# Rebalancing the chunk-sum columns among TensorE, VectorE and ScalarE in the group-norm statistics pass, with a new layout of the discarded-output scratch

A Trainium2 kernel in raw Bass, reviewed for correctness before it was run.

## The reference

~~~python
import numpy as np
import jax
import jax.numpy as jnp
def _softmax(x, axis=-1):
    return jax.nn.softmax(x, axis=axis)
def _gelu(x):
    return jax.nn.gelu(x, approximate=True)
def _silu(x):
    return jax.nn.silu(x)
def _sigmoid(x):
    return jax.nn.sigmoid(x)
def _layernorm(x, axis=-1, eps=1e-5):
    m = jnp.mean(x, axis=axis, keepdims=True)
    v = jnp.var(x, axis=axis, keepdims=True)
    return (x - m) / jnp.sqrt(v + eps)
def _scatter_add(tgt, idx, src, axis=0):
    return tgt.at[idx].add(src)
def _segment_sum(src, seg, n):
    return jax.ops.segment_sum(src, seg, n)
kernel_name = 'mk_conv_preact_d1_conv_nchw64_bc1bca'
def setup_inputs(seed: int = 0):
    np.random.seed(seed)
    _w = jnp.asarray
    def _rec_inputs():
        import jax
        import jax.numpy as jnp
        _gk = jax.random.key(seed)
        x = -7.109e-05 + 0.9999 * jax.random.normal(jax.random.fold_in(_gk, 1), (16, 64, 256, 256), jnp.float32)
        return x
    x = _rec_inputs()
    def _L0_conv_setup():
        import jax, jax.numpy as jnp
        import numpy as np
        EPS = 1e-08
        QMAX = 127.0
        def _act_quant(x):
            xc = jnp.clip(x, -8.0, 8.0)
            s = jnp.maximum(jnp.max(jnp.abs(jax.lax.stop_gradient(xc))), EPS) / QMAX
            x_int = jnp.clip(jnp.round(xc / s), -QMAX, QMAX)
            return xc + jax.lax.stop_gradient(x_int * s - xc)
        def _weight_quant(w):
            s = jnp.maximum(jnp.mean(jnp.abs(w), axis=(1, 2, 3), keepdims=True), EPS)
            w_q = jnp.clip(jnp.round(w / s), -1.0, 1.0)
            return w + jax.lax.stop_gradient(w_q * s - w)
        key = jax.random.key(seed)
        k1, k2 = jax.random.split(key)
        x = jax.random.normal(k1, (16, 64, 256, 256), dtype=jnp.float32)
        w = jax.random.normal(k2, (64, 64, 1, 1), dtype=jnp.float32) * np.sqrt(2.0 / 64.0)
        return {'x': x, 'weight': w}
    _L0_conv_all = _L0_conv_setup()
    _L0_conv_in = {k: v for k, v in _L0_conv_all.items() if k in ('weight', )}
    del _L0_conv_all
    return {
        "x": x,
        "L0_conv_weight": _L0_conv_in["weight"],
    }
def reference(x, L0_conv_weight):
    import jax
    import jax.numpy as jnp
    def _L0_conv_ref(x, weight):
        import jax, jax.numpy as jnp
        import numpy as np
        EPS = 1e-08
        QMAX = 127.0
        def _act_quant(x):
            xc = jnp.clip(x, -8.0, 8.0)
            s = jnp.maximum(jnp.max(jnp.abs(jax.lax.stop_gradient(xc))), EPS) / QMAX
            x_int = jnp.clip(jnp.round(xc / s), -QMAX, QMAX)
            return xc + jax.lax.stop_gradient(x_int * s - xc)
        def _weight_quant(w):
            s = jnp.maximum(jnp.mean(jnp.abs(w), axis=(1, 2, 3), keepdims=True), EPS)
            w_q = jnp.clip(jnp.round(w / s), -1.0, 1.0)
            return w + jax.lax.stop_gradient(w_q * s - w)
        xq = _act_quant(x)
        wq = _weight_quant(weight)
        return jax.lax.conv_general_dilated(xq, wq, window_strides=(1, 1), padding=((0, 0), (0, 0)), lhs_dilation=(1, 1), rhs_dilation=(1, 1), dimension_numbers=('NCHW', 'OIHW', 'NCHW'), feature_group_count=1)
    def _gn(v, G=32, eps=1e-5):
        B_, C_, H_, W_ = v.shape
        g = v.reshape(B_, G, C_ // G, H_, W_)
        m = jnp.mean(g, axis=(2, 3, 4), keepdims=True)
        s = jnp.var(g, axis=(2, 3, 4), keepdims=True)
        return ((g - m) / jnp.sqrt(s + eps)).reshape(v.shape)
    def _ln_c(v, eps=1e-6):
        m = jnp.mean(v, axis=1, keepdims=True)
        s = jnp.var(v, axis=1, keepdims=True)
        return (v - m) / jnp.sqrt(s + eps)
    def _ln_t(v, eps=1e-5):
        m = jnp.mean(v, axis=-1, keepdims=True)
        s = jnp.var(v, axis=-1, keepdims=True)
        return (v - m) / jnp.sqrt(s + eps)
    def _to_tokens(v):
        B_, C_, H_, W_ = v.shape
        return v.reshape(B_, C_, H_ * W_).transpose(0, 2, 1)
    def _from_tokens(t, like):
        B_, C_, H_, W_ = like.shape
        return t.transpose(0, 2, 1).reshape(B_, C_, H_, W_)
    x = x + _L0_conv_ref(_gn(x), L0_conv_weight)
    return x
_drawn_inputs = setup_inputs
def setup_inputs(seed=0):
    import zlib
    import numpy as np
    out = dict(_drawn_inputs(seed))
    spreads = {}
    factors = {}
    for name, (base, spread) in spreads.items():
        noise = np.random.default_rng([zlib.crc32(name.encode()), seed]).standard_normal(out[name].shape)
        drawn = base * np.exp(spread * noise) if base else spread * noise
        out[name] = jnp.asarray(drawn.astype(out[name].dtype))
    for name, factor in factors.items():
        out[name] = (out[name] * factor).astype(out[name].dtype)
    return out
~~~

## The kernel before

This version passed the check below.

~~~python
from contextlib import ExitStack
import concourse.bass as bass
from concourse import mybir
ALU = mybir.AluOpType
ACT = mybir.ActivationFunctionType
AX_X = mybir.AxisListType.X
F32 = mybir.dt.float32
BF16 = mybir.dt.bfloat16
P = 128
COLS = 4096
HALF = COLS // 2
KEPT = 4
RING1 = 7
RING2 = 8
SLOTS = RING1 + KEPT
TURN = 2 * RING1
BANK = 512
R = 8
GROUPS_NORM = 32
GN_EPS = 1e-5
QUANT_EPS = 1e-8
QMAX = 127.0
CLIP = 8.0
ROUND = 1.5 * 2**23
SUM_DVE = BANK
def preact_quant_conv_kernel(nc: bass.Bass, x: bass.AP, weight: bass.AP, out: bass.AP):
    B, C, H, W = x.shape
    PIX = H * W
    CO = weight.shape[0]
    assert CO == C and 2 * C == P
    CH_G = C // GROUPS_NORM
    group_size = CH_G * PIX
    Q = P // R
    CLASSES = R // CH_G
    GP = P // CLASSES
    CHUNKS = B * C // R
    TILES = B * C // P
    TC = PIX // COLS
    SHORT = (PIX - KEPT * COLS) // Q
    TURNS = (CHUNKS - TC) // TURN
    SHIFT = (-(CHUNKS - RING1)) % RING1
    EARLY = SLOTS + KEPT
    assert PIX // Q == COLS and TC * R == P and TILES * TC == CHUNKS
    assert TC + TURNS * TURN == CHUNKS and TURNS == 2 * KEPT and EARLY < TC and TC == 2 * RING2
    def sum_split(cols):
        by_pe = {COLS: 5 * BANK, SHORT: 4 * BANK}[cols]
        return by_pe, cols - by_pe - SUM_DVE
    x_2d = x.rearrange("b c h w -> (b c) (h w)")
    x_first = x_2d[0:P, KEPT * COLS:PIX].rearrange("(k r) (q f) -> k q r f", r=R, q=Q)
    x_groups = x_2d.rearrange("(k r) (q f) -> k q r f", r=R, q=Q)
    x_rows = x_2d.rearrange("(t p) (c f) -> t c p f", p=P, f=COLS)
    out_rows = out.rearrange("b c h w -> (b c) (h w)").rearrange("(t p) (c f) -> t c p f", p=P, f=COLS)
    w_rows = weight.rearrange("o i a b -> o (i a b)")
    with ExitStack() as ctx:
        def sb(name, shape, dt=F32):
            return ctx.enter_context(nc.sbuf_tensor(name, shape, dt))
        def sem(name):
            return ctx.enter_context(nc.semaphore(name))
        ring = sb("ring", [P, SLOTS, COLS])
        halves = ring[:, :, :].rearrange("p s (h f) -> p (s h) f", h=2)
        levels = sb("levels", [P, 2, HALF])
        ints = sb("ints", [P, 2, HALF], BF16)
        kept_squares = levels[:, 0, :]
        act_junk = [ints[:, 0, b * 1024:(b + 1) * 1024] for b in range(2)]
        dve_junk = [ints[:, 1, b * SUM_DVE:(b + 1) * SUM_DVE] for b in range(2)]
        pair_junk = ints[:, 1, :]
        act_sums = sb("act_sums", [P, 2])
        dve_sums = sb("dve_sums", [P, 2])
        kept_sums = sb("kept_sums", [P, KEPT])
        kept_sq_sums = sb("kept_sq_sums", [P, 2 * KEPT])
        kept_sq_maxs = sb("kept_sq_maxs", [P, 2 * KEPT])
        kept_row = sb("kept_row", [P, 4])
        kept_table = sb("kept_table", [P, TC])
        group_stats = sb("group_stats", [P, 2, CHUNKS])
        square_sums = sb("square_sums", [P, CHUNKS])
        square_maxs = sb("square_maxs", [P, CHUNKS])
        largest = sb("largest", [P, 1])
        peak = sb("peak", [1, 2])
        amax = sb("amax", [P, 8])
        row_stats = sb("row_stats", [P, 2, TILES])
        act_affine = sb("act_affine", [P, 2, TILES])
        tile_affine = sb("tile_affine", [P, 2, 2, 1])
        out_scale = sb("out_scale", [P, 1])
        w_small = sb("w_small", [P, 4])
        w_lhsT = sb("w_lhsT", [P, P], BF16)
        ident = sb("ident", [P, P])
        neg_mean_of = sb("neg_mean_of", [P, P])
        ones_row = sb("ones_row", [1, P])
        own_chunk = sb("own_chunk", [P, TC])
        bench, taken = levels[:, 1, :], [0]
        def small(cols):
            taken[0] += cols
            assert taken[0] <= HALF
            return bench[:, taken[0] - cols:taken[0]]
        w_wide = small(P)
        w_below = small(P)
        w_tern = small(P // 2).bitcast(BF16)
        ident_bf = small(P // 2).bitcast(BF16)
        class_at = small(Q * CLASSES)
        in_class = small(CLASSES)
        var_eps = small(CHUNKS)
        std = small(CHUNKS)
        work = small(2 * CHUNKS).rearrange("p (s n) -> p s n", s=2)
        by_row = small(2 * CHUNKS).rearrange("p (s t k) -> p s t k", s=2, t=TILES)
        kept_work = small(TC)
        product = ctx.enter_context(nc.psum_tensor("product", [P, 2, HALF], F32))
        banks = product[:, :, :].rearrange("p h (b n) -> p (h b) n", n=BANK)
        parts_ps = [banks[:, b, 0:SUM_DVE] for b in range(2)]
        means_ps = [banks[:, 2 + b, 0:1] for b in range(2)]
        w_ps = banks[:, 4, 0:P]
        var_ps = banks[:, 5, 0:CHUNKS]
        row_ps = banks[0:1, 6, 0:P]
        peak_ps = banks[:, 7, 0:1]
        w_cleared = sem("w_cleared")
        w_loaded = sem("w_loaded")
        filled = sem("filled")
        masked = sem("masked")
        masks_ready = sem("masks_ready")
        consts_ready = sem("consts_ready")
        w_tern_ready = sem("w_tern_ready")
        w_transposed = sem("w_transposed")
        w_lhsT_ready = sem("w_lhsT_ready")
        kept_loaded = [sem(f"kept_loaded{c}") for c in range(KEPT)]
        kept_summed = sem("kept_summed")
        kept_means = sem("kept_means")
        kept_squared = sem("kept_squared")
        kept_merged = sem("kept_merged")
        grouped = [sem(f"grouped{s}") for s in range(RING1)]
        act_summed = sem("act_summed")
        dve_summed = sem("dve_summed")
        part_made = sem("part_made")
        mean_made = sem("mean_made")
        mean_kept = sem("mean_kept")
        squared = sem("squared")
        maxed = sem("maxed")
        var_made = sem("var_made")
        var_kept = sem("var_kept")
        std_guess = sem("std_guess")
        rows_maxed = sem("rows_maxed")
        row_turned = sem("row_turned")
        peak_kept = sem("peak_kept")
        peak_spread = sem("peak_spread")
        amax_guess = sem("amax_guess")
        quant_ready = sem("quant_ready")
        vec_step = sem("vec_step")
        loaded = [sem(f"loaded{s}") for s in range(SLOTS)]
        tile_affine_set = sem("tile_affine_set")
        scaled = sem("scaled")
        round_done = sem("round_done")
        clip_done = sem("clip_done")
        multiplied = sem("multiplied")
        combined = sem("combined")
        kept_stored = [sem(f"kept_stored{c}") for c in range(KEPT)]
        stored = [sem(f"stored{s}") for s in range(SLOTS)]
        def slot1(i):
            return (i + SHIFT) % RING1
        def loads1(i, t):
            first = [k for k in range(RING1) if slot1(k) == slot1(i)][0]
            return t * (16 * TURN // RING1) + 16 * ((i - first) // RING1 + 1)
        def cols1(i):
            return SHORT if i < TC else COLS
        def slot2(t, c):
            if isinstance(t, int) and t == 0 and c < EARLY:
                return RING1 + c if c < KEPT else c - KEPT
            return (c - EARLY + TC) % RING2
        def uses2(t, c):
            if isinstance(t, int) and t == 0 and c < EARLY:
                return 1
            return t * (TC // RING2) + ((c - EARLY) // RING2 + 2)
        block = ctx.enter_context(nc.Block())
        @block.sync
        def _(sp):
            for c in range(KEPT):
                sp.dma_start(ring[:, RING1 + c, :], x_rows[0, c]).then_inc(kept_loaded[c], 16)
            def load1(i, t):
                s = slot1(i)
                k = t * TURN + i
                src = x_first[i] if i < TC else x_groups[k]
                if i >= RING1:
                    sp.wait_ge(maxed, t * TURN + (i - RING1 + 1))
                sp.dma_start(ring[:, s, 0:cols1(i)], src).then_inc(grouped[s], 16)
            for i in range(TC):
                load1(i, 0)
            with sp.Fori(0, TURNS) as t:
                for i in range(TC, TC + TURN):
                    load1(i, t)
            def load2(t, c):
                s = slot2(t, c)
                first = isinstance(t, int) and t == 0
                if first and c < SLOTS:
                    sp.wait_ge(maxed, CHUNKS - SLOTS + c + 1)
                elif first and c < EARLY:
                    sp.wait_ge(kept_stored[c - SLOTS], 16)
                else:
                    sp.wait_ge(stored[s], 16 * (uses2(t, c) - 1))
                sp.dma_start(ring[:, s, :], x_rows[t, c]).then_inc(loaded[s], 16)
            for c in range(KEPT, TC):
                load2(0, c)
            with sp.Fori(1, TILES) as t:
                for c in range(TC):
                    load2(t, c)
            for c in range(KEPT):
                sp.wait_ge(kept_stored[c], 16)
            for s in range(SLOTS):
                last = max(n for n in range(KEPT, CHUNKS) if slot2(n // TC, n % TC) == s)
                sp.wait_ge(stored[s], 16 * uses2(last // TC, last % TC))
        @block.gpsimd
        def _(pool):
            pool.memset(w_wide, 0.0).then_inc(w_cleared, 1)
            pool.memset(own_chunk[:, :], 1.0).then_inc(filled, 1)
            pool.memset(class_at, 1.0).then_inc(filled, 1)
            pool.memset(ident[:, :], 0.0).then_inc(filled, 1)
            pool.memset(ident_bf, 0.0).then_inc(filled, 1)
            pool.wait_ge(filled, 4)
            per_class = class_at.rearrange("p (q j) -> p q j", j=CLASSES)
            tables = [(own_chunk[:, :], [[R, TC]], R), (per_class, [[R, Q], [CH_G, CLASSES]], CH_G)]
            for table, steps, width in tables:
                pool.affine_select(out=table, in_=table, compare_op=ALU.is_ge, fill=0.0, base=0,
                                   pattern=[[-a, n] for a, n in steps], channel_multiplier=1).then_inc(masked, 1)
            pool.wait_ge(masked, 2)
            for table, steps, width in tables:
                pool.affine_select(out=table, in_=table, compare_op=ALU.is_ge, fill=0.0, base=width - 1,
                                   pattern=steps, channel_multiplier=-1).then_inc(masks_ready, 1)
            for m in (ident[:, :], ident_bf):
                pool.affine_select(out=m, in_=m, compare_op=ALU.not_equal, fill=1.0, base=0,
                                   pattern=[[-1, P]], channel_multiplier=1).then_inc(consts_ready, 1)
        CONSTS = 2 + 2
        @block.scalar
        def _(act):
            act.wait_ge(w_cleared, 1)
            for b in range(2):
                rows = slice(b * C, (b + 1) * C)
                act.dma_start(w_wide[rows, rows], w_rows).then_inc(w_loaded, 16)
            def sums(i, t):
                cols, share = cols1(i), sum_split(cols1(i))[1]
                act.wait_ge(grouped[slot1(i)], loads1(i, t))
                nc.scalar.activation(act_junk[i % 2][:, 0:share], ring[:, slot1(i), cols - share:cols], ACT.Copy,
                                     accum_out=act_sums[:, i % 2:i % 2 + 1]).then_inc(act_summed, 1)
            def squares(i, t):
                k = t * TURN + i
                chunk = ring[:, slot1(i), 0:cols1(i)]
                act.wait_ge(mean_kept, k + 1)
                nc.scalar.activation(chunk, chunk, ACT.Square, bias=group_stats[:, 0, bass.ds(k, 1)],
                                     accum_out=square_sums[:, bass.ds(k, 1)]).then_inc(squared, 1)
            def squares_of_kept(t):
                act.wait_ge(kept_means, 1)
                nc.scalar.activation(kept_squares, halves[:, bass.ds(t + 2 * RING1, 1), :], ACT.Square,
                                     bias=kept_row[:, 1:2],
                                     accum_out=kept_sq_sums[:, bass.ds(t, 1)]).then_inc(kept_squared, 1)
            def turn(t, last=False):
                for i in range(TC, TC + TURN):
                    if not (last and i + 1 == TC + TURN):
                        sums(i + 1, t)
                    squares(i, t)
                    if i == TC + 1:
                        squares_of_kept(t)
            sums(0, 0)
            for i in range(TC):
                sums(i + 1, 0)
                squares(i, 0)
            with act.Fori(0, TURNS - 1) as t:
                turn(t)
            turn(TURNS - 1, last=True)
            act.wait_ge(var_kept, 1)
            nc.scalar.activation(std, var_eps, ACT.Sqrt).then_inc(std_guess, 1)
            act.wait_ge(peak_spread, 1)
            nc.scalar.activation(amax[:, 0:1], peak_ps, ACT.Sqrt).then_inc(amax_guess, 1)
            act.wait_ge(quant_ready, 1)
            def store(t, c):
                s = slot2(t, c)
                done = kept_stored[c] if isinstance(t, int) and t == 0 and c < KEPT else stored[s]
                act.wait_ge(combined, t * (2 * TC) + 2 * (c + 1))
                act.dma_start(out_rows[t, c], ring[:, s, :]).then_inc(done, 16)
            def row_tile(t):
                for c in range(TC):
                    a = c // RING2
                    if c % RING2 == 0:
                        nc.scalar.activation(tile_affine[:, a, :, :], act_affine[:, :, bass.ds(t, 1)],
                                             ACT.Copy).then_inc(tile_affine_set, 1)
                        act.wait_ge(tile_affine_set, t * 2 + (a + 1))
                    s = slot2(t, c)
                    if isinstance(t, int) and t == 0 and c < KEPT:
                        act.wait_ge(kept_loaded[c], 16)
                    else:
                        act.wait_ge(loaded[s], 16 * uses2(t, c))
                    for h in range(2):
                        if not (isinstance(t, int) and t == 0 and c == 0):
                            act.wait_ge(round_done, t * (2 * TC) + (2 * c + h - 1))
                        nc.scalar.activation(levels[:, h, :], halves[:, 2 * s + h, :], ACT.Identity,
                                             bias=tile_affine[:, a, 1, :],
                                             scale=tile_affine[:, a, 0, :]).then_inc(scaled, 1)
                    if c > 0:
                        store(t, c - 1)
                    elif not isinstance(t, int):
                        store(t - 1, TC - 1)
            row_tile(0)
            with act.Fori(1, TILES) as t:
                row_tile(t)
            store(TILES - 1, TC - 1)
        @block.vector
        def _(dve):
            steps = [0]
            def then(instruction):
                steps[0] += 1
                instruction.then_inc(vec_step, 1)
                dve.wait_ge(vec_step, steps[0])
            nc.vector.memset(ones_row[:, :], 1.0).then_inc(consts_ready, 1)
            dve.wait_ge(masks_ready, 2)
            then(nc.vector.tensor_reduce(in_class, class_at.rearrange("p (q j) -> p j q", j=CLASSES), AX_X, ALU.add))
            nc.vector.tensor_scalar(neg_mean_of[:, :].rearrange("p (q j e) -> p q j e", q=Q, j=CLASSES),
                                    in_class.rearrange("p (q j e) -> p q j e", q=1, e=1)
                                    .broadcast_to([P, Q, CLASSES, CH_G]),
                                    -1.0 / group_size, None, ALU.mult).then_inc(consts_ready, 1)
            dve.wait_ge(w_loaded, 32)
            then(nc.vector.tensor_reduce(w_small[:, 0:1], w_wide, AX_X, ALU.add, apply_absolute_value=True))
            then(nc.vector.tensor_scalar(w_small[:, 1:2], w_small[:, 0:1], 1.0 / C, QUANT_EPS, ALU.mult, ALU.max))
            then(nc.vector.tensor_scalar(w_small[:, 2:3], w_small[:, 1:2], 0.5, None, ALU.mult))
            then(nc.vector.tensor_scalar(w_small[:, 3:4], w_small[:, 1:2], -0.5, None, ALU.mult))
            then(nc.vector.tensor_scalar(w_below, w_wide, w_small[:, 3:4], None, ALU.is_lt))
            nc.vector.scalar_tensor_tensor(w_tern, w_wide, w_small[:, 2:3], w_below,
                                           ALU.is_gt, ALU.subtract).then_inc(w_tern_ready, 1)
            dve.wait_ge(w_transposed, 1)
            nc.vector.tensor_copy(w_lhsT[:, :], w_ps).then_inc(w_lhsT_ready, 1)
            for c in range(KEPT):
                dve.wait_ge(kept_loaded[c], 16)
                then(nc.vector.scalar_tensor_tensor(pair_junk, halves[:, 2 * (RING1 + c), :], 0.0,
                                                    halves[:, 2 * (RING1 + c) + 1, :], ALU.add, ALU.add,
                                                    accum_out=kept_sums[:, c:c + 1]))
            then(nc.vector.tensor_reduce(kept_row[:, 0:1], kept_sums[:, :], AX_X, ALU.add))
            nc.vector.tensor_scalar(kept_table[:, :], own_chunk[:, :], kept_row[:, 0:1], None,
                                    ALU.mult).then_inc(kept_summed, 1)
            def sums(i, t):
                by_pe = sum_split(cols1(i))[0]
                dve.wait_ge(part_made, t * TURN + (i + 1))
                nc.vector.scalar_tensor_tensor(dve_junk[i % 2], parts_ps[i % 2], -float(group_size // GP),
                                               ring[:, slot1(i), by_pe:by_pe + SUM_DVE], ALU.mult, ALU.add,
                                               accum_out=dve_sums[:, i % 2:i % 2 + 1]).then_inc(dve_summed, 1)
            def keep_mean(i, t):
                k = t * TURN + i
                dve.wait_ge(mean_made, k + 1)
                nc.vector.tensor_copy(group_stats[:, 0, bass.ds(k, 1)], means_ps[i % 2]).then_inc(mean_kept, 1)
            def maxima(i, t):
                k = t * TURN + i
                dve.wait_ge(squared, k + 1)
                nc.vector.tensor_reduce(square_maxs[:, bass.ds(k, 1)], ring[:, slot1(i), 0:cols1(i)], AX_X,
                                        ALU.max).then_inc(maxed, 1)
            def maxima_of_kept(t):
                dve.wait_ge(kept_squared, t + 1)
                return nc.vector.tensor_reduce(kept_sq_maxs[:, bass.ds(t, 1)], kept_squares, AX_X, ALU.max)
            def merge_kept():
                then(nc.vector.tensor_reduce(kept_row[:, 2:3], kept_sq_sums[:, :], AX_X, ALU.add))
                nc.vector.scalar_tensor_tensor(square_sums[:, 0:TC], own_chunk[:, :], kept_row[:, 2:3],
                                               square_sums[:, 0:TC], ALU.mult, ALU.add).then_inc(kept_merged, 1)
                then(nc.vector.tensor_reduce(kept_row[:, 3:4], kept_sq_maxs[:, :], AX_X, ALU.max))
                then(nc.vector.scalar_tensor_tensor(square_maxs[:, 0:TC], own_chunk[:, :], kept_row[:, 3:4],
                                                    square_maxs[:, 0:TC], ALU.mult, ALU.max))
            def turn(t, last=False):
                for i in range(TC, TC + TURN):
                    if not (last and i + 2 >= TC + TURN):
                        sums(i + 2, t)
                    if not (last and i + 1 >= TC + TURN):
                        keep_mean(i + 1, t)
                    else:
                        dve.wait_ge(var_made, 1)
                        nc.vector.tensor_scalar(var_eps, var_ps, -1.0, GN_EPS,
                                                ALU.mult, ALU.add).then_inc(var_kept, 1)
                    maxima(i, t)
                    if i == TC + 1:
                        if last:
                            then(maxima_of_kept(t))
                            merge_kept()
                        else:
                            maxima_of_kept(t)
            sums(0, 0)
            sums(1, 0)
            keep_mean(0, 0)
            for i in range(TC):
                sums(i + 2, 0)
                keep_mean(i + 1, 0)
                maxima(i, 0)
            dve.wait_ge(mean_kept, TC)
            then(nc.vector.tensor_tensor(kept_work, own_chunk[:, :], group_stats[:, 0, 0:TC], ALU.mult))
            nc.vector.tensor_reduce(kept_row[:, 1:2], kept_work, AX_X, ALU.add).then_inc(kept_means, 1)
            with dve.Fori(0, TURNS - 1) as t:
                turn(t)
            turn(TURNS - 1, last=True)
            half_rstd = group_stats[:, 1, :]
            dve.wait_ge(std_guess, 1)
            then(nc.vector.reciprocal(work[:, 0, :], std))
            then(nc.vector.tensor_tensor(work[:, 1, :], work[:, 0, :], var_eps, ALU.mult))
            then(nc.vector.tensor_tensor(work[:, 0, :], work[:, 1, :], std, ALU.add))
            then(nc.vector.reciprocal(half_rstd, work[:, 0, :]))
            dve.wait_ge(maxed, CHUNKS)
            then(nc.vector.tensor_tensor(work[:, 0, :], square_maxs[:, :], half_rstd, ALU.mult))
            then(nc.vector.tensor_tensor(work[:, 1, :], work[:, 0, :], half_rstd, ALU.mult))
            nc.vector.tensor_reduce(largest[:, :], work[:, 1, :], AX_X, ALU.max).then_inc(rows_maxed, 1)
            own = own_chunk[:, :].rearrange("p (t k) -> p t k", t=1).broadcast_to([P, TILES, TC])
            stats = group_stats[:, :, :].rearrange("p s (t k) -> p s t k", k=TC)
            for i in range(2):
                then(nc.vector.tensor_tensor(by_row[:, i, :, :], stats[:, i, :, :], own, ALU.mult))
            then(nc.vector.tensor_reduce(row_stats[:, :, :], by_row, AX_X, ALU.add))
            dve.wait_ge(row_turned, 1)
            then(nc.vector.tensor_reduce(peak[:, 0:1], row_ps, AX_X, ALU.max))
            then(nc.vector.tensor_scalar(peak[:, 0:1], peak[:, 0:1], 4.0, CLIP * CLIP, ALU.mult, ALU.min))
            nc.vector.tensor_scalar(peak[:, 1:2], peak[:, 0:1], QUANT_EPS * QUANT_EPS, None,
                                    ALU.max).then_inc(peak_kept, 1)
            dve.wait_ge(amax_guess, 1)
            then(nc.vector.reciprocal(amax[:, 1:2], amax[:, 0:1]))
            then(nc.vector.tensor_tensor(amax[:, 2:3], amax[:, 1:2], peak_ps, ALU.mult))
            then(nc.vector.tensor_tensor(amax[:, 3:4], amax[:, 2:3], amax[:, 0:1], ALU.add))
            then(nc.vector.reciprocal(amax[:, 4:5], amax[:, 3:4]))
            then(nc.vector.tensor_scalar(amax[:, 5:6], amax[:, 4:5], 4.0 * QMAX, None, ALU.mult))
            then(nc.vector.tensor_scalar(act_affine[:, 0, :], row_stats[:, 1, :], amax[:, 5:6], None, ALU.mult))
            then(nc.vector.tensor_tensor(act_affine[:, 1, :], act_affine[:, 0, :], row_stats[:, 0, :], ALU.mult))
            nc.vector.tensor_scalar(out_scale[:, :], amax[:, 3:4], 0.5 / QMAX, w_small[:, 1:2],
                                    ALU.mult, ALU.mult).then_inc(quant_ready, 1)
            dve.wait_ge(quant_ready, 1)
            def quantise(h, u):
                dve.wait_ge(scaled, u + 1)
                nc.vector.tensor_scalar(ints[:, h, :], levels[:, h, :], ROUND, -ROUND,
                                        ALU.add, ALU.add).then_inc(round_done, 1)
                dve.wait_ge(round_done, u + 1)
                nc.vector.tensor_scalar(ints[:, h, :], ints[:, h, :], QMAX, -QMAX,
                                        ALU.min, ALU.max).then_inc(clip_done, 1)
            def combine(s, h, u):
                dve.wait_ge(multiplied, u + 1)
                part = halves[:, 2 * s + h, :]
                nc.vector.scalar_tensor_tensor(part, product[:, h, :], out_scale[:, :], part,
                                               ALU.mult, ALU.add).then_inc(combined, 1)
            quantise(0, 0)
            def row_tile(t, last=False):
                for c in range(TC):
                    for h in range(2):
                        u = t * (2 * TC) + (2 * c + h)
                        if not (last and c + 1 == TC and h == 1):
                            quantise(1 - h, u + 1)
                        combine(slot2(t, c), h, u)
            row_tile(0)
            with dve.Fori(1, TILES - 1) as t:
                row_tile(t)
            row_tile(TILES - 1, last=True)
        @block.tensor
        def _(pe):
            pe.wait_ge(consts_ready, CONSTS)
            pe.wait_ge(w_tern_ready, 1)
            pe.matmul(w_ps, w_tern, ident_bf, start=True, stop=True).then_inc(w_transposed, 1)
            def part(i, t):
                by_pe = sum_split(cols1(i))[0]
                pe.wait_ge(grouped[slot1(i)], loads1(i, t))
                for n in range(by_pe // BANK):
                    mm = pe.matmul(parts_ps[i % 2], neg_mean_of[:, :], ring[:, slot1(i), n * BANK:(n + 1) * BANK],
                                   start=(n == 0), stop=(n + 1 == by_pe // BANK))
                mm.then_inc(part_made, 1)
            def mean(i, t):
                pe.wait_ge(dve_summed, t * TURN + (i + 1))
                pe.matmul(means_ps[i % 2], neg_mean_of[:, :], dve_sums[:, i % 2:i % 2 + 1], start=True, stop=False)
                if i < TC:
                    if i == 0:
                        pe.wait_ge(kept_summed, 1)
                    pe.matmul(means_ps[i % 2], neg_mean_of[:, :], kept_table[:, i:i + 1], start=False, stop=False)
                pe.wait_ge(act_summed, t * TURN + (i + 1))
                pe.matmul(means_ps[i % 2], neg_mean_of[:, :], act_sums[:, i % 2:i % 2 + 1],
                          start=False, stop=True).then_inc(mean_made, 1)
            def turn(t, last=False):
                for i in range(TC, TC + TURN):
                    mean(i, t)
                    if not (last and i + 2 >= TC + TURN):
                        part(i + 2, t)
            part(0, 0)
            part(1, 0)
            for i in range(TC):
                mean(i, 0)
                part(i + 2, 0)
            with pe.Fori(0, TURNS - 1) as t:
                turn(t)
            turn(TURNS - 1, last=True)
            pe.wait_ge(kept_merged, 1)
            pe.wait_ge(squared, CHUNKS)
            pe.matmul(var_ps, neg_mean_of[:, :], square_sums[:, :], start=True, stop=True).then_inc(var_made, 1)
            pe.wait_ge(rows_maxed, 1)
            pe.matmul(row_ps, largest[:, :], ident[:, :], start=True, stop=True).then_inc(row_turned, 1)
            pe.wait_ge(peak_kept, 1)
            pe.matmul(peak_ps, ones_row[:, :], peak[:, 1:2], start=True, stop=True).then_inc(peak_spread, 1)
            pe.wait_ge(w_lhsT_ready, 1)
            pe.wait_ge(quant_ready, 1)
            def row_tile(t):
                for c in range(TC):
                    for h in range(2):
                        u = t * (2 * TC) + (2 * c + h)
                        pe.wait_ge(clip_done, u + 1)
                        if not (isinstance(t, int) and t == 0 and c == 0):
                            pe.wait_ge(combined, u - 1)
                        for n in range(HALF // BANK):
                            mm = pe.matmul(product[:, h, n * BANK:(n + 1) * BANK], w_lhsT[:, :],
                                           ints[:, h, n * BANK:(n + 1) * BANK], start=True, stop=True)
                        mm.then_inc(multiplied, 1)
            row_tile(0)
            with pe.Fori(1, TILES) as t:
                row_tile(t)
_INS = ['x', 'L0_conv_weight']
_OUTS = [((16, 64, 256, 256), 'float32')]
def kernel(**inputs):
    import numpy as _np
    import concourse.bacc as _bacc
    from concourse import mybir as _mybir
    from concourse.bass_utils import run_bass_kernel_spmd as _run
    nc = _bacc.Bacc("TRN2", target_bir_lowering=False, num_devices=1)
    arrays, args = {}, []
    for name in _INS:
        a = _np.ascontiguousarray(inputs[name])
        arrays[f"in_{name}_dram"] = a
        args.append(nc.dram_tensor(f"in_{name}_dram", a.shape, _mybir.dt.from_np(a.dtype), kind="ExternalInput").ap())
    for i, (shape, dtype) in enumerate(_OUTS):
        dt = _mybir.dt.from_np(_np.dtype(dtype))
        args.append(nc.dram_tensor(f"out_{i}_dram", shape, dt, kind="ExternalOutput").ap())
    preact_quant_conv_kernel(nc, *args)
    r = _run(nc, [arrays], core_ids=[0])
    return r.results[0]["out_0_dram"]
~~~

## The change

The statistics pass splits each chunk's columns among three engines: TensorE sums leading 512-column blocks, VectorE adds one block while folding in the PSUM partial, and ScalarE sums the rest through `accum_out`. This version moves one block per chunk from TensorE to ScalarE, so the split becomes 2048/512/1536 for full chunks and 1536/512/1024 for short ones. ScalarE's elementwise output is discarded and now needs 1536 columns. Its two scratch views are therefore re-cut from the two halves of `ints`, which stays idle until quantisation.

~~~diff
--- before.py
+++ after.py
@@ -42,9 +42,9 @@
     EARLY = SLOTS + KEPT
     assert PIX // Q == COLS and TC * R == P and TILES * TC == CHUNKS
     assert TC + TURNS * TURN == CHUNKS and TURNS == 2 * KEPT and EARLY < TC and TC == 2 * RING2
     def sum_split(cols):
-        by_pe = {COLS: 5 * BANK, SHORT: 4 * BANK}[cols]
+        by_pe = {COLS: 4 * BANK, SHORT: 3 * BANK}[cols]
         return by_pe, cols - by_pe - SUM_DVE
     x_2d = x.rearrange("b c h w -> (b c) (h w)")
     x_first = x_2d[0:P, KEPT * COLS:PIX].rearrange("(k r) (q f) -> k q r f", r=R, q=Q)
     x_groups = x_2d.rearrange("(k r) (q f) -> k q r f", r=R, q=Q)
@@ -60,9 +60,9 @@
         halves = ring[:, :, :].rearrange("p s (h f) -> p (s h) f", h=2)
         levels = sb("levels", [P, 2, HALF])
         ints = sb("ints", [P, 2, HALF], BF16)
         kept_squares = levels[:, 0, :]
-        act_junk = [ints[:, 0, b * 1024:(b + 1) * 1024] for b in range(2)]
+        act_junk = [ints[:, 0, 0:1536] if b else ints[:, 1, 512:2048] for b in range(2)]
         dve_junk = [ints[:, 1, b * SUM_DVE:(b + 1) * SUM_DVE] for b in range(2)]
         pair_junk = ints[:, 1, :]
         act_sums = sb("act_sums", [P, 2])
         dve_sums = sb("dve_sums", [P, 2])
~~~

## The check

The check is the build for the chip, then a run in the instruction-level simulator with its race detector on. The run must end, and the outputs must be finite and agree with the reference within bounds. The ways it can end:

A. it passes
B. a data race: two accesses to the same memory (SBUF, PSUM or DRAM) that nothing orders, a PSUM bank conflict among them
C. a semaphore race: a wait that different increments can meet, or an increment or clear that is not ordered with a wait and can change what the wait sees
D. deadlock or hang: instructions wait on each other for ever, whether the build finds the cycle, the simulator stops, or the run times out
E. NaN or inf turns up in an output or on the way
F. wrong values: finite, but they differ from the reference by more than the check allows
G. a read of memory that was never written or still holds another tile's data, or an access out of bounds
H. the build refuses the kernel: no space, an operand or instruction that the hardware rules do not allow, or a check of the builder such as low-precision accumulation
I. the chip stops the program with an error

## The review, before the run

**Column cover.** `SHORT` is (65536 − 4·4096)/16 = 3072.
- Full chunks: TensorE reads 0:2048, VectorE 2048:2560, ScalarE `cols - share:cols` = 2560:4096.
- Short chunks: 0:1536, 1536:2048, 2048:3072.

There is no gap or overlap, and all three slices derive from `sum_split`. Both `by_pe` values are whole banks, so `start=(n == 0)` and `stop` still land on the first and last matmul. Each `parts_ps` output fits one bank.

**Counts.** No increment or wait changed. `part_made`, `dve_summed`, `act_summed`, `mean_made` and `mean_kept` still rise once per chunk, so the deadlock and semaphore picture is that of the passing version.

**Numerics.** The factor `-float(group_size // GP)` does not depend on the split. Only fp32 summation order moves.

**Bounds and space.** Both `act_junk` views are 1536 wide, equal to the largest share. No allocation grew.

**Scratch in `ints`.** This is the doubtful place. The writers in the statistics phase are now:
- ScalarE, even chunks: `ints[:, 1, 512:2048]` (512:1536 for short chunks).
- ScalarE, odd chunks: `ints[:, 0, 0:1536]`.
- VectorE, even chunks: `dve_junk[0]` = `ints[:, 1, 0:512]`.
- VectorE, odd chunks: `dve_junk[1]` = `ints[:, 1, 512:1024]`.
- VectorE before the loop: `pair_junk = ints[:, 1, :]`, the whole half, four times.

Previously ScalarE wrote only half 0 and VectorE only half 1, so nothing had to order them. Now even ScalarE chunks share half 1 with `pair_junk` and with `dve_junk[1]`. The layout avoids `dve_junk[0]` of the same parity, but the engines run at different chunk indices.

**`pair_junk` against ScalarE `sums(0, 0)`.** VectorE's write waits on `kept_loaded[c]` and its own `vec_step`. ScalarE's write of `ints[:, 1, 512:1536]` follows `w_cleared` and `act.wait_ge(grouped[slot1(i)], loads1(i, t))`. ScalarE waits on nothing from VectorE before its first `mean_kept` wait, in `squares(0, 0)`, after `sums(0)` and `sums(1)`. In the other direction, VectorE takes nothing from ScalarE's sums before `pair_junk`. The loads are issued in order on the SP queue, but their completions use different semaphores, and a DMA's issue order does not order its consumers. Both instructions write columns 512:1536 with no path between them.

**`dve_junk[1]` against ScalarE's even chunk.** Take odd j. VectorE `sums(j)` waits `part_made` ≥ j+1. TensorE's `part(j)` follows `mean(j-2)`, which waits `act_summed` ≥ j−1, so ScalarE's `sums(0..j-2)` are finished. The earlier `maxima(j-3)` adds only that `squares(j-3)` is finished. ScalarE's `sums(j-1)` comes after `squares(j-3)` and writes `act_junk[0]`, because j−1 is even. Nothing makes VectorE's `sums(j)` wait for it. In reverse, ScalarE's `sums(j-1)` has only seen `mean_kept` ≥ j−2, which VectorE signals before it issues `sums(j)`. The pair is unordered from j = 1, where ScalarE `sums(0)` meets VectorE `sums(1)`, and through every later odd chunk.

**Consequence.** These outputs are never read; only the accumulators are. The values would survive, but two engines still write the same SBUF bytes unordered, which a race detector reports. The passing version kept the two engines' scratch disjoint and double-buffered each.

**Safe neighbours.** Successive uses of one `act_junk` view are separated by `squares`, which waits on `mean_kept`. `dve_junk` reuse is separated by `keep_mean`. Quantisation writes `ints` only after `quant_ready` and `scaled`, well after all sums. The kept squares live in `levels[:, 0, :]`, which this edit leaves alone.

A disjoint layout exists: 2·1536 + 2·512 is exactly the 4096 columns of `ints`. `pair_junk` would still need another home or an ordering wait.

**Least trust.** `act_junk = [ints[:, 0, 0:1536] if b else ints[:, 1, 512:2048] ...]`, read against `pair_junk` and `dve_junk[1]`. The remaining doubt is whether the detector reports write-write pairs that may not coincide in simulated time.

A 0.11, B 0.85, C 0.01, D 0.005, E 0.005, F 0.01, G 0.005, H 0.004, I 0.001

Forecast: B.

## The result

The version failed with a data race.

~~~text
RaceCondition: Single-core race (core 0)
WRITE(ints) without proper synchronization with prior op WRITE(ints) which is DVE instruction #14, but this WRITE is only synchronized with DVE instructions through #0.
Prior Instruction I-1140 : DVE TensorScalarPtr wait:S[kept_loaded3]>=16 out=[dt.bfloat16@ints_set+2048:[[4096, 128], [1, 2048]], dt.float32@kept_sums_set+3:[[4, 128], [1, 1]]] in=[dt.float32@ring_set+40960:[[45056, 128], [1, 2048]], 0, dt.float32@ring_set+43008:[[45056, 128], [1, 2048]]] op0=AluOpType.add reverse0=False op1=AluOpType.add reverse1=False apply_transpose=False is_tensor_scalar_addr=False is_scalar_tensor_tensor=True is_tensor_tensor_scan=False negate_second_output=False  update:S[vec_step]++1
Current Instruction I-393 : ACT Activation wait:S[grouped5]>=16 out=[dt.bfloat16@ints_set+2560:[[4096, 128], [1, 1024]], dt.float32@act_sums_set:[[2, 128], [1, 1]]] in=[dt.float32@ring_set+22528:[[45056, 128], [1, 1024]], 0, 1, 0] func=ActivationFunctionType.Copy  update:S[act_summed]++1
~~~

## Why

**The fault.** The change recuts ScalarE's discard scratch as `act_junk = [ints[:, 0, 0:1536] if b else ints[:, 1, 512:2048] for b in range(2)]`. It leaves `dve_junk` and `pair_junk = ints[:, 1, :]` where they were. Before the change ScalarE discarded only into half 0 of `ints` and VectorE only into half 1. No semaphore had to order them there, and for some pairs none did. Now even chunks on ScalarE write into VectorE's half.

**Reading the message.**
- Prior write: `ints_set+2048`, 2048 elements, is all of half 1, so it is `pair_junk`. `kept_sums_set+3`, `kept_loaded3` and ring offset 40960 = 10·4096 (slot `RING1 + 3`) make it c = 3. Counting VectorE's compute instructions from 1 gives three for `ones_row`, `in_class` and `neg_mean_of`, six for the weights, one copy to `w_lhsT`, then four pair sums. The last of these is #14.
- Current write: `CHUNKS` is 128, so `SHIFT` is (−121) mod 7 = 5 and `slot1(0)` is 5. Input offset 22528 = 5·4096 + 2048 with 1024 elements is the short chunk's 2048:3072. Output `ints_set+2560` is half 1, column 512. This is ScalarE's `sums(0, 0)`.

**Why nothing orders them.** Before `sums(0, 0)` ScalarE has waited only on `w_cleared`, raised by GpSimd, and on `grouped[5]`, raised by a load that waits on nothing (`load1` waits only for i ≥ `RING1`). Neither carries progress from VectorE, hence "through #0". ScalarE's first wait on VectorE is `mean_kept` in `squares(0, 0)`, which comes later. In the other direction, VectorE's pair sums wait on nothing that follows a ScalarE sum. Columns 512:1536 of half 1 are written by both.

**A second overlap, from the code only.** `dve_junk[1]` is half 1, 512:1024, also inside ScalarE's even view. VectorE's `sums(1, 0)` waits for `part_made` ≥ 2, and TensorE's first two parts wait on no ScalarE sum. ScalarE's `sums(0, 0)` is therefore unordered with it. The same holds for VectorE's odd chunk j against ScalarE's chunk j−1. The run stopped at the first report, so it does not show this pair.

**Repair.** No repair is shown. A small one the code supports (not run) makes all five views free of unordered overlap and keeps the new split and `act_junk`:

~~~python
dve_junk = [ints[:, 1, 0:SUM_DVE], ints[:, 0, 1536:2048]]
pair_junk = kept_squares
~~~

The four views in `ints` then tile its 4096 columns exactly. `pair_junk` moves to `levels[:, 0, :]`, which has the right width. Its next writer is ScalarE's `squares_of_kept`, behind `act.wait_ge(kept_means, 1)`. VectorE raises `kept_means` after all the pair sums. This would remove the shared bytes rather than silence the check. Moving only `pair_junk` would leave the second overlap.

The new `sum_split` numbers do not themselves race. They cause the need for 1536 columns, which two views can no longer take from one half of 2048.

**Not settled.** The run ended at the race, so it shows neither whether the outputs agree with the reference nor whether a further fault follows. It also does not show whether the new split is faster.

## On a chip

By the code, probably only the checker objects: none of the contested bytes is ever read as scratch, the sums go to separate `accum_out` columns, and quantisation rewrites `ints` before using it. The Trainium skill's "The Big Picture" page calls unsynchronised access to the same memory a real hazard and names a hardware error on PSUM, and this overlap is in SBUF. No chip run is shown.

## The review in hindsight

The review was right, and it named the exact pair the tool reported. The deciding step was to list every statistics-phase writer of `ints` with its column range, instead of checking only the view that had changed. It then asked what ScalarE has waited for before `sums(0, 0)`: "ScalarE waits on nothing from VectorE before its first `mean_kept` wait". That is the tool's "only synchronized with DVE instructions through #0" in other words.

It also saw that avoiding the same-parity `dve_junk` is not enough, because VectorE and ScalarE run at different chunk indices. That second finding holds by the code, but the run reported only the first pair.

Its stated doubt was whether the detector reports write-write pairs that may not coincide in simulated time. The detector reported this pair for missing synchronization; the message gives no times, so it does not say whether the two writes coincided. The review noted that `pair_junk` needs another home or an ordering wait but did not name one. `kept_squares` has the width and is already ordered by `kept_means`.

## What to carry to other kernels

When a scratch region is recut, list every writer and reader of the whole buffer with its column range, including one-off users ahead of the loop, and find what orders each overlapping pair in which one writes, whether the two are on different engines or on the same one. Output that is thrown away still counts: the race detector reported two writes whose values no instruction reads. A layout with no semaphores between engines may rest on disjoint addresses alone, so growing one view can remove the only protection there was.
